# First full version of the fused graph-attention layer: five hand-synchronised engine programs over groups of four graphs, with hi/lo float32r matmuls

A Trainium2 kernel in raw Bass, reviewed for correctness before it was run.

## The reference

~~~python
import numpy as np
import jax
import jax.numpy as jnp
def _softmax(x, axis=-1):
    return jax.nn.softmax(x, axis=axis)
def _gelu(x):
    return jax.nn.gelu(x, approximate=True)
def _silu(x):
    return jax.nn.silu(x)
def _sigmoid(x):
    return jax.nn.sigmoid(x)
def _layernorm(x, axis=-1, eps=1e-05):
    m = jnp.mean(x, axis=axis, keepdims=True)
    v = jnp.var(x, axis=axis, keepdims=True)
    return (x - m) / jnp.sqrt(v + eps)
def _scatter_add(tgt, idx, src, axis=0):
    return tgt.at[idx].add(src)
def _segment_sum(src, seg, n):
    return jax.ops.segment_sum(src, seg, n)
kernel_name = 'mk_adj_seq_d1_adj_r2_b36a2c'
def setup_inputs(seed: int=0):
    np.random.seed(seed)
    _w = jnp.asarray
    def _rec_inputs():
        import jax
        import jax.numpy as jnp
        _gk = jax.random.key(seed)
        x = -0.0005207 + 1.001 * jax.random.normal(jax.random.fold_in(_gk, 1), (64, 128, 256), jnp.float32)
        _a = jax.random.bernoulli(jax.random.fold_in(_gk, 2), 0.0625, (64, 128, 128))
        adj = _a
        return (x, adj)
    x, adj = _rec_inputs()
    def _L0_gnn_setup():
        import jax, jax.numpy as jnp
        import numpy as np
        HIDDEN = 256
        HEADS = 8
        HEAD_DIM = HIDDEN // HEADS
        D_FF = 4 * HIDDEN
        NEG = -1000000000.0
        def _layernorm(x, g, b, eps=1e-05):
            mu = jnp.mean(x, axis=-1, keepdims=True)
            var = jnp.var(x, axis=-1, keepdims=True)
            return (x - mu) * jax.lax.rsqrt(var + eps) * g + b
        key = jax.random.key(seed)
        ks = jax.random.split(key, 16)
        B, S = (2, 1024)
        s = 1.0 / np.sqrt(HIDDEN)
        inp = {'x': jax.random.normal(ks[0], (B, S, HIDDEN), dtype=jnp.float32), 'adj_mask': jax.random.bernoulli(ks[1], 0.5, (B, S, S)), 'ln1_g': jnp.ones((HIDDEN,), jnp.float32), 'ln1_b': jnp.zeros((HIDDEN,), jnp.float32), 'ln2_g': jnp.ones((HIDDEN,), jnp.float32), 'ln2_b': jnp.zeros((HIDDEN,), jnp.float32), 'Wq': jax.random.uniform(ks[2], (HIDDEN, HIDDEN), jnp.float32, -s, s), 'bq': jnp.zeros((HIDDEN,), jnp.float32), 'Wk': jax.random.uniform(ks[3], (HIDDEN, HIDDEN), jnp.float32, -s, s), 'bk': jnp.zeros((HIDDEN,), jnp.float32), 'Wv': jax.random.uniform(ks[4], (HIDDEN, HIDDEN), jnp.float32, -s, s), 'bv': jnp.zeros((HIDDEN,), jnp.float32), 'Wo': jax.random.uniform(ks[5], (HIDDEN, HIDDEN), jnp.float32, -s, s), 'bo': jnp.zeros((HIDDEN,), jnp.float32), 'W1': jax.random.uniform(ks[6], (HIDDEN, D_FF), jnp.float32, -s, s), 'b1': jnp.zeros((D_FF,), jnp.float32), 'W2': jax.random.uniform(ks[7], (D_FF, HIDDEN), jnp.float32, -1.0 / np.sqrt(D_FF), 1.0 / np.sqrt(D_FF)), 'b2': jnp.zeros((HIDDEN,), jnp.float32)}
        return inp
    _L0_gnn_all = _L0_gnn_setup()
    _L0_gnn_in = {k: v for k, v in _L0_gnn_all.items() if k in ('ln1_g', 'ln1_b', 'ln2_g', 'ln2_b', 'Wq', 'bq', 'Wk', 'bk', 'Wv', 'bv', 'Wo', 'bo', 'W1', 'b1', 'W2', 'b2')}
    del _L0_gnn_all
    return {'x': x, 'adj': adj, 'L0_gnn_ln1_g': _L0_gnn_in['ln1_g'], 'L0_gnn_ln1_b': _L0_gnn_in['ln1_b'], 'L0_gnn_ln2_g': _L0_gnn_in['ln2_g'], 'L0_gnn_ln2_b': _L0_gnn_in['ln2_b'], 'L0_gnn_Wq': _L0_gnn_in['Wq'], 'L0_gnn_bq': _L0_gnn_in['bq'], 'L0_gnn_Wk': _L0_gnn_in['Wk'], 'L0_gnn_bk': _L0_gnn_in['bk'], 'L0_gnn_Wv': _L0_gnn_in['Wv'], 'L0_gnn_bv': _L0_gnn_in['bv'], 'L0_gnn_Wo': _L0_gnn_in['Wo'], 'L0_gnn_bo': _L0_gnn_in['bo'], 'L0_gnn_W1': _L0_gnn_in['W1'], 'L0_gnn_b1': _L0_gnn_in['b1'], 'L0_gnn_W2': _L0_gnn_in['W2'], 'L0_gnn_b2': _L0_gnn_in['b2']}
def reference(x, adj, L0_gnn_ln1_g, L0_gnn_ln1_b, L0_gnn_ln2_g, L0_gnn_ln2_b, L0_gnn_Wq, L0_gnn_bq, L0_gnn_Wk, L0_gnn_bk, L0_gnn_Wv, L0_gnn_bv, L0_gnn_Wo, L0_gnn_bo, L0_gnn_W1, L0_gnn_b1, L0_gnn_W2, L0_gnn_b2):
    import jax
    import jax.numpy as jnp
    def _L0_gnn_ref(x, adj_mask, ln1_g, ln1_b, ln2_g, ln2_b, Wq, bq, Wk, bk, Wv, bv, Wo, bo, W1, b1, W2, b2):
        import jax, jax.numpy as jnp
        import numpy as np
        HIDDEN = 256
        HEADS = 8
        HEAD_DIM = HIDDEN // HEADS
        D_FF = 4 * HIDDEN
        NEG = -1000000000.0
        def _layernorm(x, g, b, eps=1e-05):
            mu = jnp.mean(x, axis=-1, keepdims=True)
            var = jnp.var(x, axis=-1, keepdims=True)
            return (x - mu) * jax.lax.rsqrt(var + eps) * g + b
        B, S, H = x.shape
        nx = _layernorm(x, ln1_g, ln1_b)
        q = (nx @ Wq + bq).reshape(B, S, HEADS, HEAD_DIM)
        k = (nx @ Wk + bk).reshape(B, S, HEADS, HEAD_DIM)
        v = (nx @ Wv + bv).reshape(B, S, HEADS, HEAD_DIM)
        scores = jnp.einsum('bqhd,bkhd->bhqk', q, k) / np.sqrt(HEAD_DIM)
        scores = jnp.where(adj_mask[:, None, :, :], scores, NEG)
        attn = jax.nn.softmax(scores, axis=-1)
        out = jnp.einsum('bhqk,bkhd->bqhd', attn, v).reshape(B, S, H)
        out = out @ Wo + bo
        x = x + out
        nx = _layernorm(x, ln2_g, ln2_b)
        mlp = jax.nn.gelu(nx @ W1 + b1, approximate=False) @ W2 + b2
        return x + mlp
    x = _L0_gnn_ref(x, adj, L0_gnn_ln1_g, L0_gnn_ln1_b, L0_gnn_ln2_g, L0_gnn_ln2_b, L0_gnn_Wq, L0_gnn_bq, L0_gnn_Wk, L0_gnn_bk, L0_gnn_Wv, L0_gnn_bv, L0_gnn_Wo, L0_gnn_bo, L0_gnn_W1, L0_gnn_b1, L0_gnn_W2, L0_gnn_b2)
    return x
_drawn_inputs = setup_inputs
def setup_inputs(seed=0):
    import zlib
    import numpy as np
    out = dict(_drawn_inputs(seed))
    spreads = {'L0_gnn_ln1_g': (1.0, 0.547),
     'L0_gnn_ln1_b': (0.0, 0.1),
     'L0_gnn_ln2_g': (1.0, 0.2),
     'L0_gnn_ln2_b': (0.0, 0.382),
     'L0_gnn_bq': (0.0, 0.8),
     'L0_gnn_bk': (0.0, 0.8),
     'L0_gnn_bv': (0.0, 0.1),
     'L0_gnn_bo': (0.0, 0.1),
     'L0_gnn_b1': (0.0, 0.1),
     'L0_gnn_b2': (0.0, 0.1)}
    factors = {}
    for name, (base, spread) in spreads.items():
        noise = np.random.default_rng([zlib.crc32(name.encode()), seed]).standard_normal(out[name].shape)
        drawn = base * np.exp(spread * noise) if base else spread * noise
        out[name] = jnp.asarray(drawn.astype(out[name].dtype))
    for name, factor in factors.items():
        out[name] = (out[name] * factor).astype(out[name].dtype)
    return out
~~~

## The kernel

A first version; none has passed the check yet.

The kernel computes the whole layer (two layer norms, masked 8-head attention, exact-GELU MLP, residuals) for 64 graphs in 16 groups of four, with the MLP of group i-1 interleaved into the attention of group i. Layer-norm gains and biases are folded into the weights and the projection biases. The dense matmuls run as three float32r passes over hi/lo splits to keep fp32 accuracy. Every engine has its own program and loop, ordered only by counting semaphores whose targets are linear in the group index.

~~~python
from contextlib import ExitStack
import concourse.bass as bass
from concourse import mybir
F32 = mybir.dt.float32
F32R = mybir.dt.float32r
I32 = mybir.dt.int32
U8 = mybir.dt.uint8
ALU = mybir.AluOpType
ACT = mybir.ActivationFunctionType
P = 128
G = 4
HEADS = 8
EPS = 1e-5
MASKED = 1e30
RSQRT_GUESS = 1597463007.0
NEWTON = 3
RS_STEPS = 5 + 3 * NEWTON
BANK_COLS = 512
TA, TB, WA, WB = 4, 5, 6, 7
def wait(eng, sem, value):
    if isinstance(value, int) and value <= 0:
        return
    eng.wait_ge(sem, value)
def graph_layer(nc, x, adj, ln1_g, ln1_b, ln2_g, ln2_b, Wq, bq, Wk, bk, Wv, bv, Wo, bo, W1, b1, W2, b2, out):
    B, S, H = x.shape
    FF = W1.shape[1]
    NG = B // G
    D = H // HEADS
    KC = H // P
    FC = FF // P
    R = P // D
    TOK = G * P
    SCALE = float(D) ** -0.5
    assert S == P and D == 32 and TOK == BANK_COLS and KC == 2
    with ExitStack() as ctx:
        def sb(name, shape, dt=F32):
            return ctx.enter_context(nc.sbuf_tensor(name, shape, dt))
        def sem(name):
            return ctx.enter_context(nc.semaphore(name))
        ps = ctx.enter_context(nc.psum_tensor("ps", [P, 8, BANK_COLS], F32))
        w_hi = sb("w_hi", [P, 4, KC, H], F32R)
        w_lo = sb("w_lo", [P, 4, KC, H], F32R)
        w1_hi = sb("w1_hi", [P, KC, FF], F32R)
        w1_lo = sb("w1_lo", [P, KC, FF], F32R)
        w2_hi = sb("w2_hi", [P, FC, H], F32R)
        w2_lo = sb("w2_lo", [P, FC, H], F32R)
        stage_a = sb("stage_a", [P, 4, KC, H])
        stage_b = sb("stage_b", [P, KC, FF])
        stage_c = sb("stage_c", [P, FC, H])
        g1c, b1c, g2c, b2c = (sb(n, [P, KC]) for n in ("g1c", "b1c", "g2c", "b2c"))
        bqkv = sb("bqkv", [P, 3, KC])
        bff = sb("bff", [P, FC])
        qkv_bias = sb("qkv_bias", [P, 3, KC])
        ff_bias = sb("ff_bias", [P, FC])
        v_bias_wide = sb("v_bias_wide", [P, KC, P])
        bo_row = sb("bo_row", [P, H])
        b2_row = sb("b2_row", [P, H])
        o_bias_row = sb("o_bias_row", [P, H])
        ident = sb("ident", [P, P])
        x_in = sb("x_in", [P, G, H])
        adj_in = sb("adj_in", [P, G, S], U8)
        mask = sb("mask", [P, G, S])
        x_res = sb("x_res", [P, G, H])
        x_hat = sb("x_hat", [P, G, H])
        xT_hi = sb("xT_hi", [P, KC, TOK], F32R)
        xT_lo = sb("xT_lo", [P, KC, TOK], F32R)
        qT = sb("qT", [P, KC, TOK])
        kT = sb("kT", [P, KC, TOK])
        v_sb = sb("v_sb", [P, G, H])
        masked = sb("masked", [P, HEADS, S])
        row_max = sb("row_max", [P, HEADS])
        neg_max = sb("neg_max", [P, HEADS])
        prob = sb("prob", [P, HEADS, S])
        row_sum = sb("row_sum", [P, HEADS])
        inv_sum = sb("inv_sum", [P, HEADS])
        prob_n = sb("prob_n", [P, HEADS, S])
        pT = sb("pT", [P, HEADS, S])
        oT_hi = sb("oT_hi", [P, KC, P], F32R)
        oT_lo = sb("oT_lo", [P, KC, P], F32R)
        x2 = sb("x2", [P, G, H])
        x2_res = sb("x2_res", [P, G, H])
        x2_hat = sb("x2_hat", [P, G, H])
        x2T_hi = sb("x2T_hi", [P, KC, TOK], F32R)
        x2T_lo = sb("x2T_lo", [P, KC, TOK], F32R)
        h_f32 = sb("h_f32", [P, 2, TOK])
        h_hi = sb("h_hi", [P, FC, TOK], F32R)
        h_lo = sb("h_lo", [P, FC, TOK], F32R)
        y_out = sb("y_out", [P, G, H])
        st = [sb(f"st{n}", [P, G, 6]) for n in (1, 2)]
        mv = [sb(f"mv{n}", [P, G, 2]) for n in (1, 2)]
        neg_mu = [sb(f"neg_mu{n}", [P, G]) for n in (1, 2)]
        rstd = [sb(f"rstd{n}", [P, G]) for n in (1, 2)]
        var_eps = sb("var_eps", [P, G])
        neg_half = sb("neg_half", [P, G])
        nt = sb("nt", [P, G])
        half_bits = sb("half_bits", [P, G], I32)
        wa_in, wb_in, wc_in, vec_in = (sem(n) for n in ("wa_in", "wb_in", "wc_in", "vec_in"))
        x_loaded, adj_loaded, y_stored = (sem(n) for n in ("x_loaded", "adj_loaded", "y_stored"))
        ident_ready, bias_mm, bias_ready, wide_ready, orow_mm, orow_ready, w_ready, fold = (
            sem(n) for n in ("ident_ready", "bias_mm", "bias_ready", "wide_ready", "orow_mm", "orow_ready",
                             "w_ready", "fold"))
        pe_xT, pe_qk, pe_v, pe_score, pe_pT, pe_pv, pe_wo, pe_x2T, pe_w1, pe_w2 = (
            sem(n) for n in ("pe_xT", "pe_qk", "pe_v", "pe_score", "pe_pT", "pe_pv", "pe_wo", "pe_x2T",
                             "pe_w1", "pe_w2"))
        xT_hi_ok, qk_ok, exp_ok, x2T_hi_ok, h_f32_ok, h_hi_ok, pT_a_ok, oT_hi_ok = (
            sem(n) for n in ("xT_hi_ok", "qk_ok", "exp_ok", "x2T_hi_ok", "h_f32_ok", "h_hi_ok", "pT_a_ok",
                             "oT_hi_ok"))
        xT_lo_ok, v_ok, max_ok, neg_max_ok, inv_ok, x2T_lo_ok, h_lo_ok, pT_b_ok, oT_lo_ok, x2_ok, y_ok = (
            sem(n) for n in ("xT_lo_ok", "v_ok", "max_ok", "neg_max_ok", "inv_ok", "x2T_lo_ok", "h_lo_ok",
                             "pT_b_ok", "oT_lo_ok", "x2_ok", "y_ok"))
        stats_ok = [sem(f"stats{n}_ok") for n in (1, 2)]
        mv_ok = [sem(f"mv{n}_ok") for n in (1, 2)]
        rs_step = [sem(f"rs_step{n}") for n in (1, 2)]
        prob_n_ok, x_hat_ok, x_res_ok, x2_res_ok, x2_hat_ok, mask_ok = (
            sem(n) for n in ("prob_n_ok", "x_hat_ok", "x_res_ok", "x2_res_ok", "x2_hat_ok", "mask_ok"))
        block = ctx.enter_context(nc.Block())
        @block.sync
        def _(sp):
            def load_group(i, first_graph):
                wait(sp, x_hat_ok, i * G)
                wait(sp, x_res_ok, i * G)
                wait(sp, mask_ok, i)
                sp.dma_start(x_in[:, :, :], x[bass.ds(first_graph, G)].rearrange("g p d -> p g d")).then_inc(x_loaded, 16)
                sp.dma_start(adj_in[:, :, :], adj[bass.ds(first_graph, G)].rearrange("g p d -> p g d")).then_inc(adj_loaded, 16)
            def store_group(m, first_graph):
                for j in range(G):
                    wait(sp, y_ok, m * G + (j + 1))
                    sp.dma_start(out[bass.ds(first_graph + j, 1)].rearrange("g p d -> p (g d)"),
                                 y_out[:, j, :]).then_inc(y_stored, 16)
            for n, w in enumerate((Wq, Wk, Wv, Wo)):
                sp.dma_start(stage_a[:, n, :, :], w.rearrange("(c p) n -> p c n", p=P)).then_inc(wa_in, 16)
            load_group(0, 0)
            sp.dma_start(stage_b[:, :, :], W1.rearrange("(c p) n -> p c n", p=P)).then_inc(wb_in, 16)
            sp.dma_start(stage_c[:, :, :], W2.rearrange("(c p) n -> p c n", p=P)).then_inc(wc_in, 16)
            load_group(1, G)
            with sp.Fori(1, NG - 1) as i:
                ahead = sp.snap(i * G + G)
                behind = [sp.snap(i * G - G + j) for j in range(G)]
                load_group(i + 1, ahead)
                for j in range(G):
                    sp.wait_ge(y_ok, i * G - G + (j + 1))
                    sp.dma_start(out[bass.ds(behind[j], 1)].rearrange("g p d -> p (g d)"),
                                 y_out[:, j, :]).then_inc(y_stored, 16)
            store_group(NG - 2, (NG - 2) * G)
            store_group(NG - 1, (NG - 1) * G)
            sp.wait_ge(y_stored, 16 * B)
        @block.tensor
        def _(pe):
            def split_mm(dst, pairs):
                passes = [p for sh, sl, mh, ml in pairs for p in ((sh, mh), (sh, ml), (sl, mh))]
                for n, (s, m) in enumerate(passes):
                    last = pe.matmul(dst, s, m, start=(n == 0), stop=(n == len(passes) - 1))
                return last
            def transpose_group(src, done):
                for c in range(KC):
                    for j in range(G):
                        last = pe.transpose(ps[:, TA + c, j * P:(j + 1) * P], src[:, j, c * P:(c + 1) * P], ident[:, :])
                    last.then_inc(done, 1)
            def qkv(i):
                wait(pe, x_hat_ok, i * G + G)
                transpose_group(x_hat, pe_xT)
                wait(pe, xT_hi_ok, i * KC + KC)
                wait(pe, xT_lo_ok, i * KC + KC)
                for n in range(2):
                    for c in range(KC):
                        cols = slice(c * P, (c + 1) * P)
                        split_mm(ps[:, n * KC + c, :],
                                 [(w_hi[:, n, k, cols], w_lo[:, n, k, cols], xT_hi[:, k, :], xT_lo[:, k, :])
                                  for k in range(KC)]).then_inc(pe_qk, 1)
                wait(pe, x2_ok, i * G)
                wait(pe, y_ok, i * G - G)
                for j, bank in enumerate((WA, WB, TA, TB)):
                    rows = slice(j * P, (j + 1) * P)
                    split_mm(ps[:, bank, 0:H],
                             [(xT_hi[:, k, rows], xT_lo[:, k, rows], w_hi[:, 2, k, :], w_lo[:, 2, k, :])
                              for k in range(KC)]).then_inc(pe_v, 1)
            def scores(i, j):
                if j == 0:
                    wait(pe, qk_ok, i * 4 + 4)
                rows = slice(j * P, (j + 1) * P)
                for c in range(KC):
                    for r in range(R):
                        part = slice(r * D, (r + 1) * D)
                        last = pe.matmul(ps[:, r, c * P:(c + 1) * P], qT[part, c, rows], kT[part, c, rows],
                                         start=True, stop=True)
                last.then_inc(pe_score, 1)
            def transpose_probs(i, j):
                if j == 0:
                    wait(pe, v_ok, i * G + G)
                else:
                    wait(pe, oT_hi_ok, i * G + j)
                    wait(pe, oT_lo_ok, i * G + j)
                for c in range(KC):
                    wait(pe, prob_n_ok, i * G * KC + (j * KC + c + 1))
                    for r in range(R):
                        last = pe.transpose(ps[:, TA + c, r * P:(r + 1) * P], prob_n[:, c * R + r, :], ident[:, :])
                    last.then_inc(pe_pT, 1)
            def attend(i, j):
                wait(pe, pT_a_ok, i * G + (j + 1))
                wait(pe, pT_b_ok, i * G + (j + 1))
                for c in range(KC):
                    for r in range(R):
                        h = c * R + r
                        last = pe.matmul(ps[r * D:(r + 1) * D, TA, c * P:(c + 1) * P], v_sb[:, j, h * D:(h + 1) * D],
                                         pT[:, h, :], start=True, stop=True)
                last.then_inc(pe_pv, 1)
            def project(i, j):
                wait(pe, oT_hi_ok, i * G + (j + 1))
                wait(pe, oT_lo_ok, i * G + (j + 1))
                wait(pe, x2_ok, i * G + j)
                split_mm(ps[:, WA, 0:H], [(oT_hi[:, k, :], oT_lo[:, k, :], w_hi[:, 3, k, :], w_lo[:, 3, k, :])
                                          for k in range(KC)]).then_inc(pe_wo, 1)
            def mlp_up(m):
                wait(pe, x2_hat_ok, m * G + G)
                wait(pe, v_ok, m * G + 2 * G if not last_mlp[0] else NG * G)
                transpose_group(x2_hat, pe_x2T)
                wait(pe, x2T_hi_ok, m * KC + KC)
                wait(pe, x2T_lo_ok, m * KC + KC)
                if last_mlp[0]:
                    wait(pe, x2_ok, NG * G)
                    wait(pe, y_ok, (NG - 1) * G)
                for f in range(FC):
                    cols = slice(f * P, (f + 1) * P)
                    if f >= 2:
                        wait(pe, h_hi_ok, m * FC + (f - 1))
                    split_mm(ps[:, WA + f % 2, :],
                             [(w1_hi[:, k, cols], w1_lo[:, k, cols], x2T_hi[:, k, :], x2T_lo[:, k, :])
                              for k in range(KC)]).then_inc(pe_w1, 1)
            def mlp_down(m, j, half=None):
                rows = slice(j * P, (j + 1) * P)
                passes = [p for f in range(FC) for p in ((h_hi[:, f, rows], w2_hi[:, f, :]),
                                                         (h_hi[:, f, rows], w2_lo[:, f, :]),
                                                         (h_lo[:, f, rows], w2_hi[:, f, :]))]
                first, end = {None: (0, 3 * FC), 0: (0, 3 * FC // 2), 1: (3 * FC // 2, 3 * FC)}[half]
                if first == 0:
                    wait(pe, h_hi_ok, m * FC + FC)
                    wait(pe, h_lo_ok, m * FC + FC)
                    wait(pe, y_ok, m * G + j)
                for n in range(first, end):
                    last = pe.matmul(ps[:, WB, 0:H], *passes[n], start=(n == 0), stop=(n == 3 * FC - 1))
                if end == 3 * FC:
                    last.then_inc(pe_w2, 1)
            last_mlp = [False]
            def body(i, with_mlp):
                m = i - 1
                down = (lambda j, half=None: mlp_down(m, j, half)) if with_mlp else (lambda j, half=None: None)
                qkv(i)
                scores(i, 0)
                if with_mlp:
                    mlp_up(m)
                transpose_probs(i, 0)
                scores(i, 1)
                attend(i, 0)
                down(0)
                transpose_probs(i, 1)
                scores(i, 2)
                project(i, 0)
                attend(i, 1)
                down(1)
                transpose_probs(i, 2)
                scores(i, 3)
                project(i, 1)
                attend(i, 2)
                down(2)
                transpose_probs(i, 3)
                project(i, 2)
                down(3, 0)
                attend(i, 3)
                down(3, 1)
                project(i, 3)
            pe.wait_ge(wa_in, 64)
            pe.wait_ge(vec_in, 16 * 10)
            for n in range(3):
                for c in range(KC):
                    for k in range(KC):
                        pe.matmul(ps[:, 0, n * KC + c:n * KC + c + 1], stage_a[:, n, k, c * P:(c + 1) * P],
                                  b1c[:, k:k + 1], start=(k == 0), stop=(k == KC - 1))
            pe.wait_ge(wb_in, 16)
            for f in range(FC):
                for k in range(KC):
                    last = pe.matmul(ps[:, 0, 8 + f:9 + f], stage_b[:, k, f * P:(f + 1) * P], b2c[:, k:k + 1],
                                     start=(k == 0), stop=(k == KC - 1))
            last.then_inc(bias_mm, 1)
            pe.wait_ge(wide_ready, 1)
            for k in range(KC):
                last = pe.matmul(ps[:, 1, 0:H], v_bias_wide[:, k, :], stage_a[:, 3, k, :], start=(k == 0), stop=(k == KC - 1))
            last.then_inc(orow_mm, 1)
            pe.wait_ge(ident_ready, 2)
            pe.wait_ge(orow_ready, 1)
            pe.wait_ge(w_ready, 12)
            body(0, False)
            with pe.Fori(1, NG) as i:
                body(i, True)
            last_mlp[0] = True
            mlp_up(NG - 1)
            for j in range(G):
                mlp_down(NG - 1, j)
        @block.scalar
        def _(act):
            def copy_T(i, hi, mm_done, done):
                for c in range(KC):
                    wait(act, mm_done, i * KC + (c + 1))
                    act.copy(hi[:, c, :], ps[:, TA + c, :]).then_inc(done, 1)
            def q_k(i):
                for n, dst in enumerate((qT, kT)):
                    for c in range(KC):
                        wait(act, pe_qk, i * 4 + (n * KC + c + 1))
                        act.activation(dst[:, c, :], ps[:, n * KC + c, :], ACT.Identity,
                                       bias=qkv_bias[:, n, c:c + 1]).then_inc(qk_ok, 1)
            def exps(i, j):
                for c in range(KC):
                    wait(act, neg_max_ok, i * G * KC + (j * KC + c + 1))
                    for h in range(c * R, (c + 1) * R):
                        last = act.activation(prob[:, h, :], masked[:, h, :], ACT.Exp, bias=neg_max[:, h:h + 1],
                                              scale=SCALE, accum_out=row_sum[:, h:h + 1])
                    last.then_inc(exp_ok, 1)
            def probs_T(i, j):
                wait(act, pe_pT, i * G * KC + (j * KC + 1))
                act.copy(pT[:, 0:R, :], ps[:, TA, :].rearrange("p (h q) -> p h q", h=R)).then_inc(pT_a_ok, 1)
            def attn_hi(i, j):
                wait(act, pe_pv, i * G + (j + 1))
                act.copy(oT_hi[:, :, :], ps[:, TA, 0:KC * P].rearrange("p (c q) -> p c q", c=KC)).then_inc(oT_hi_ok, 1)
            def gelus(m):
                copy_T(m, x2T_hi, pe_x2T, x2T_hi_ok)
                for f in range(FC):
                    wait(act, pe_w1, m * FC + (f + 1))
                    if f >= 2:
                        wait(act, h_lo_ok, m * FC + (f - 1))
                    act.activation(h_f32[:, f % 2, :], ps[:, WA + f % 2, :], ACT.Gelu,
                                   bias=ff_bias[:, f:f + 1]).then_inc(h_f32_ok, 1)
                    act.activation(h_hi[:, f, :], ps[:, WA + f % 2, :], ACT.Gelu,
                                   bias=ff_bias[:, f:f + 1]).then_inc(h_hi_ok, 1)
            def body(i, with_mlp):
                copy_T(i, xT_hi, pe_xT, xT_hi_ok)
                q_k(i)
                exps(i, 0)
                if with_mlp:
                    gelus(i - 1)
                for j in range(G):
                    probs_T(i, j)
                    if j + 1 < G:
                        exps(i, j + 1)
                    attn_hi(i, j)
            for t, src in ((g1c[:, :], ln1_g), (b1c[:, :], ln1_b), (g2c[:, :], ln2_g), (b2c[:, :], ln2_b), (bqkv[:, 0, :], bq),
                           (bqkv[:, 1, :], bk), (bqkv[:, 2, :], bv), (bff[:, :], b1)):
                act.dma_start(t, src.rearrange("(c p) -> p c", p=P), allow_slow_non_contiguous=True).then_inc(vec_in, 16)
            act.dma_start(bo_row[:, :], bo.partition_broadcast(P)).then_inc(vec_in, 16)
            act.dma_start(b2_row[:, :], b2.partition_broadcast(P)).then_inc(vec_in, 16)
            act.wait_ge(bias_ready, 2)
            body(0, False)
            with act.Fori(1, NG) as i:
                body(i, True)
            gelus(NG - 1)
        @block.vector
        def _(dve):
            def stats(ln, i, j, src):
                dve.bn_stats(st[ln][:, j, :], src[:, j, :]).then_inc(stats_ok[ln], 1)
                wait(dve, stats_ok[ln], i * G + (j + 1))
                dve.bn_aggr(mv[ln][:, j, :], st[ln][:, j, :]).then_inc(mv_ok[ln], 1)
            def rsqrt_var(ln, i):
                wait(dve, mv_ok[ln], i * G + G)
                step = [0]
                def link(ins):
                    step[0] += 1
                    ins.then_inc(rs_step[ln], 1)
                    wait(dve, rs_step[ln], i * RS_STEPS + step[0])
                y = rstd[ln]
                dve.tensor_scalar(neg_mu[ln][:, :], mv[ln][:, :, 0], -1.0, None, ALU.mult).then_inc(rs_step[ln], 1)
                step[0] += 1
                link(dve.tensor_scalar(var_eps[:, :], mv[ln][:, :, 1], EPS, None, ALU.add))
                link(dve.tensor_scalar(half_bits[:, :], var_eps[:, :].bitcast(I32), 1, None, ALU.logical_shift_right))
                link(dve.tensor_scalar(y[:, :].bitcast(I32), half_bits[:, :], -1.0, RSQRT_GUESS, ALU.mult, ALU.add))
                link(dve.tensor_scalar(neg_half[:, :], var_eps[:, :], -0.5, None, ALU.mult))
                for _ in range(NEWTON):
                    link(dve.tensor_tensor(nt[:, :], y[:, :], y[:, :], ALU.mult))
                    link(dve.tensor_tensor(var_eps[:, :], nt[:, :], neg_half[:, :], ALU.mult))
                    link(dve.scalar_tensor_tensor(out=y[:, :], in0=var_eps[:, :], scalar=1.5, in1=y[:, :],
                                                  op0=ALU.add, op1=ALU.mult))
                assert step[0] == RS_STEPS
            def lo_T(i, lo, hi, hi_ok, done):
                for c in range(KC):
                    wait(dve, hi_ok, i * KC + (c + 1))
                    dve.tensor_tensor(lo[:, c, :], ps[:, TA + c, :], hi[:, c, :], ALU.subtract).then_inc(done, 1)
            def values(i):
                for j, bank in enumerate((WA, WB, TA, TB)):
                    wait(dve, pe_v, i * G + (j + 1))
                    dve.tensor_copy(v_sb[:, j, :], ps[:, bank, 0:H]).then_inc(v_ok, 1)
            def maxima(i, j):
                wait(dve, pe_score, i * G + (j + 1))
                if j == 0:
                    wait(dve, mask_ok, i + 1)
                for c in range(KC):
                    for r in range(R):
                        h = c * R + r
                        last = dve.tensor_tensor_reduce(masked[:, h, :], ps[:, r, c * P:(c + 1) * P], mask[:, j, :],
                                                        1.0, -3.0e38, ALU.add, ALU.max, row_max[:, h:h + 1])
                    last.then_inc(max_ok, 1)
                    wait(dve, max_ok, i * G * KC + (j * KC + c + 1))
                    dve.tensor_scalar(neg_max[:, c * R:(c + 1) * R], row_max[:, c * R:(c + 1) * R], -SCALE, None,
                                      ALU.mult).then_inc(neg_max_ok, 1)
            def inverse(i, j):
                wait(dve, exp_ok, i * G * KC + (j * KC + KC))
                dve.reciprocal(inv_sum[:, :], row_sum[:, :]).then_inc(inv_ok, 1)
            def probs_T(i, j):
                wait(dve, pe_pT, i * G * KC + (j * KC + KC))
                dve.tensor_copy(pT[:, R:2 * R, :], ps[:, TB, :].rearrange("p (h q) -> p h q", h=R)).then_inc(pT_b_ok, 1)
            def attn_lo(i, j):
                wait(dve, oT_hi_ok, i * G + (j + 1))
                dve.tensor_tensor(oT_lo[:, :, :], ps[:, TA, 0:KC * P].rearrange("p (c q) -> p c q", c=KC),
                                  oT_hi[:, :, :], ALU.subtract).then_inc(oT_lo_ok, 1)
            def residual(i, j):
                wait(dve, pe_wo, i * G + (j + 1))
                if j == 0:
                    wait(dve, x_res_ok, i * G + G)
                    wait(dve, x2_hat_ok, i * G)
                    wait(dve, x2_res_ok, i * G)
                dve.tensor_tensor(x2[:, j, :], ps[:, WA, 0:H], x_res[:, j, :], ALU.add).then_inc(x2_ok, 1)
                wait(dve, x2_ok, i * G + (j + 1))
                stats(1, i, j, x2)
            def gelu_lo(m):
                lo_T(m, x2T_lo, x2T_hi, x2T_hi_ok, x2T_lo_ok)
                for f in range(FC):
                    wait(dve, h_hi_ok, m * FC + (f + 1))
                    dve.tensor_tensor(h_lo[:, f, :], h_f32[:, f % 2, :], h_hi[:, f, :], ALU.subtract).then_inc(h_lo_ok, 1)
            def finish(m, j):
                wait(dve, pe_w2, m * G + (j + 1))
                wait(dve, x2_res_ok, m * G + (j + 1))
                wait(dve, y_stored, m * G * 16)
                dve.tensor_tensor(y_out[:, j, :], ps[:, WB, 0:H], x2_res[:, j, :], ALU.add).then_inc(y_ok, 1)
            def ln1_stats(i, j):
                if j == 0:
                    wait(dve, x_loaded, (i + 1) * 16)
                    wait(dve, x_hat_ok, i * G)
                stats(0, i, j, x_in)
            def body(i, with_mlp, with_next):
                m = i - 1
                lo_T(i, xT_lo, xT_hi, xT_hi_ok, xT_lo_ok)
                values(i)
                maxima(i, 0)
                inverse(i, 0)
                if with_mlp:
                    gelu_lo(m)
                for j in range(G):
                    probs_T(i, j)
                    if j + 1 < G:
                        maxima(i, j + 1)
                    attn_lo(i, j)
                    if j + 1 < G:
                        inverse(i, j + 1)
                    if j >= 1:
                        residual(i, j - 1)
                    if with_mlp:
                        finish(m, j)
                    if with_next and j < 2:
                        ln1_stats(i + 1, 2 * j)
                        ln1_stats(i + 1, 2 * j + 1)
                    if with_next and j == 2:
                        rsqrt_var(0, i + 1)
                residual(i, G - 1)
                rsqrt_var(1, i)
            for j in range(G):
                ln1_stats(0, j)
            rsqrt_var(0, 0)
            dve.wait_ge(wa_in, 64)
            dve.wait_ge(vec_in, 16 * 10)
            for n in range(3):
                for k in range(KC):
                    dve.tensor_scalar(w_hi[:, n, k, :], stage_a[:, n, k, :], g1c[:, k:k + 1], None, ALU.mult).then_inc(fold, 1)
            dve.tensor_copy(w_hi[:, 3, :, :], stage_a[:, 3, :, :]).then_inc(fold, 1)
            dve.wait_ge(fold, 7)
            for n in range(3):
                for k in range(KC):
                    dve.scalar_tensor_tensor(out=w_lo[:, n, k, :], in0=stage_a[:, n, k, :], scalar=g1c[:, k:k + 1],
                                             in1=w_hi[:, n, k, :], op0=ALU.mult, op1=ALU.subtract).then_inc(w_ready, 1)
            dve.tensor_tensor(w_lo[:, 3, :, :], stage_a[:, 3, :, :], w_hi[:, 3, :, :], ALU.subtract).then_inc(w_ready, 1)
            dve.wait_ge(bias_mm, 1)
            dve.tensor_tensor(qkv_bias[:, :, :], ps[:, 0, 0:3 * KC].rearrange("p (n c) -> p n c", n=3), bqkv[:, :, :],
                              ALU.add).then_inc(bias_ready, 1)
            dve.tensor_tensor(ff_bias[:, :], ps[:, 0, 8:8 + FC], bff[:, :], ALU.add).then_inc(bias_ready, 1)
            dve.wait_ge(bias_ready, 2)
            dve.tensor_copy(v_bias_wide[:, :, :], qkv_bias[:, 2, :].unsqueeze(2).broadcast_to([P, KC, P])).then_inc(wide_ready, 1)
            dve.wait_ge(orow_mm, 1)
            dve.tensor_tensor(o_bias_row[:, :], ps[:, 1, 0:H], bo_row[:, :], ALU.add).then_inc(orow_ready, 1)
            dve.wait_ge(wb_in, 16)
            for k in range(KC):
                dve.tensor_scalar(w1_hi[:, k, :], stage_b[:, k, :], g2c[:, k:k + 1], None, ALU.mult).then_inc(fold, 1)
            dve.wait_ge(wc_in, 16)
            for k in range(2):
                half = slice(k * FC // 2, (k + 1) * FC // 2)
                dve.tensor_copy(w2_hi[:, half, :], stage_c[:, half, :]).then_inc(fold, 1)
            dve.wait_ge(fold, 11)
            for k in range(KC):
                dve.scalar_tensor_tensor(out=w1_lo[:, k, :], in0=stage_b[:, k, :], scalar=g2c[:, k:k + 1],
                                         in1=w1_hi[:, k, :], op0=ALU.mult, op1=ALU.subtract).then_inc(w_ready, 1)
            for k in range(2):
                half = slice(k * FC // 2, (k + 1) * FC // 2)
                dve.tensor_tensor(w2_lo[:, half, :], stage_c[:, half, :], w2_hi[:, half, :], ALU.subtract).then_inc(w_ready, 1)
            dve.engine_nop().then_inc(w_ready, 1)
            body(0, False, True)
            with dve.Fori(1, NG - 1) as i:
                body(i, True, True)
            body(NG - 1, True, False)
            gelu_lo(NG - 1)
            for j in range(G):
                finish(NG - 1, j)
        @block.gpsimd
        def _(pool):
            def hold(sem, value):
                wait(pool, sem, value)
                pool.wait_ge(ident_ready, 2)
            def make_mask(i):
                hold(adj_loaded, (i + 1) * 16)
                hold(max_ok, i * G * KC)
                nc.gpsimd.tensor_scalar(mask[:, :, :], adj_in[:, :, :], MASKED, -MASKED, ALU.mult, ALU.add).then_inc(mask_ok, 1)
            def apply_ln(ln, i, dst, src, done):
                hold(rs_step[ln], (i + 1) * RS_STEPS)
                for j in range(G):
                    nc.gpsimd.tensor_scalar(dst[:, j, :], src[:, j, :], neg_mu[ln][:, j:j + 1], rstd[ln][:, j:j + 1],
                                            ALU.add, ALU.mult).then_inc(done, 1)
            def ln1(i):
                hold(pe_xT, i * KC)
                apply_ln(0, i, x_hat, x_in, x_hat_ok)
            def add_o_bias(i, j):
                wait(pool, x2_ok, i * G + (j - G + 1))
                nc.gpsimd.tensor_tensor(x_res[:, j, :], x_in[:, j, :], o_bias_row[:, :], ALU.add).then_inc(x_res_ok, 1)
            def normalise(i, j):
                wait(pool, inv_ok, i * G + (j + 1))
                for c in range(KC):
                    hs = slice(c * R, (c + 1) * R)
                    nc.gpsimd.tensor_tensor(prob_n[:, hs, :], prob[:, hs, :],
                                            inv_sum[:, hs].unsqueeze(2).broadcast_to([P, R, S]), ALU.mult).then_inc(prob_n_ok, 1)
            def add_b2(i, j):
                wait(pool, x2_ok, i * G + (j + 1))
                wait(pool, y_ok, i * G + (j - G + 1))
                nc.gpsimd.tensor_tensor(x2_res[:, j, :], x2[:, j, :], b2_row[:, :], ALU.add).then_inc(x2_res_ok, 1)
            def body(i, with_next):
                for j in range(G):
                    normalise(i, j)
                    if j >= 2:
                        add_b2(i, j - 2)
                        if with_next:
                            add_o_bias(i + 1, j - 2)
                if with_next:
                    ln1(i + 1)
                    make_mask(i + 1)
                for j in (G - 2, G - 1):
                    add_b2(i, j)
                    if with_next:
                        add_o_bias(i + 1, j)
                hold(pe_x2T, i * KC)
                apply_ln(1, i, x2_hat, x2, x2_hat_ok)
            nc.gpsimd.memset(ident[:, :], 0.0).then_inc(ident_ready, 1)
            pool.wait_ge(ident_ready, 1)
            nc.gpsimd.affine_select(out=ident[:, :], in_=ident[:, :], compare_op=ALU.not_equal, fill=1.0, base=0,
                                    pattern=[[-1, P]], channel_multiplier=1).then_inc(ident_ready, 1)
            ln1(0)
            make_mask(0)
            pool.wait_ge(orow_ready, 1)
            for j in range(G):
                add_o_bias(0, j)
            body(0, True)
            with pool.Fori(1, NG - 1) as i:
                body(i, True)
            body(NG - 1, False)
_INS = ["x", "adj"] + ["L0_gnn_" + n for n in ("ln1_g", "ln1_b", "ln2_g", "ln2_b", "Wq", "bq", "Wk", "bk", "Wv", "bv",
                                               "Wo", "bo", "W1", "b1", "W2", "b2")]
def kernel(**inputs):
    import numpy as _np
    import concourse.bacc as _bacc
    from concourse import mybir as _mybir
    from concourse.bass_utils import run_bass_kernel_spmd as _run
    nc = _bacc.Bacc("TRN2", target_bir_lowering=False, num_devices=1)
    arrays, args = {}, []
    for name in _INS:
        a = _np.ascontiguousarray(inputs[name])
        arrays[f"in_{name}"] = a
        args.append(nc.dram_tensor(f"in_{name}", a.shape, _mybir.dt.from_np(a.dtype), kind="ExternalInput").ap())
    out = nc.dram_tensor("out_0", arrays["in_x"].shape, _mybir.dt.float32, kind="ExternalOutput").ap()
    graph_layer(nc, *args, out)
    r = _run(nc, [arrays], core_ids=[0])
    return r.results[0]["out_0"]
~~~

## The check

The check is the build for the chip, then a run in the instruction-level simulator with its race detector on. The run must end, and the outputs must be finite and agree with the reference within bounds. The ways it can end:

A. it passes
B. a data race: two accesses to the same memory (SBUF, PSUM or DRAM) that nothing orders, a PSUM bank conflict among them
C. a semaphore race: a wait that different increments can meet, or an increment or clear that is not ordered with a wait and can change what the wait sees
D. deadlock or hang: instructions wait on each other for ever, whether the build finds the cycle, the simulator stops, or the run times out
E. NaN or inf turns up in an output or on the way
F. wrong values: finite, but they differ from the reference by more than the check allows
G. a read of memory that was never written or still holds another tile's data, or an access out of bounds
H. the build refuses the kernel: no space, an operand or instruction that the hardware rules do not allow, or a check of the builder such as low-precision accumulation
I. the chip stops the program with an error

## The review, before the run

**Space.** The large SBUF tensors come to about 189 KiB per partition, plus under 1 KiB of small ones. That is below the roughly 208 KiB usable. `ps` takes exactly the eight PSUM banks. There are 56 semaphores.

**Banks 0–3.** q/k are drained by ACT before `scores(i, 0)` (`wait(pe, qk_ok, i * 4 + 4)`). Later score sets follow `transpose_probs`, whose `prob_n_ok` chains back through `inverse` and `exps` to every `maxima` read. `qkv(i)` follows `xT_lo_ok`, which DVE raises after `maxima(i-1, 3)`. Row tile r always writes bank r, so no two row tiles share a bank.

**TA/TB.** In `lo_T` and `attn_lo`, ACT reads first, and DVE reads only after the `hi_ok` increment, so there the two do not read one bank together. `attend` waits for both `pT_a_ok` and `pT_b_ok`. The next transposes wait for `oT_hi_ok` and `oT_lo_ok`.

**WA/WB.** `qkv` waits for `x2_ok` at i·G and `y_ok` at (i-1)·G. `mlp_up` waits for `v_ok` at (i+1)·G. Each reuse inside the f loop waits for `h_hi_ok` of tile f-2. `project` and `mlp_down` wait for the previous residual and finish reads.

**SBUF reuse.**
- `prob` heads 4–7: ACT's `probs_T` wait covers only c=0. But `neg_max_ok` for j+1 follows DVE's wait on both halves, so `normalise` has finished reading.
- `x_in` in `add_o_bias(i+1, 0)` has no load wait of its own. Its `x2_ok` target i·G+1 is raised at DVE's j=1 step, after `ln1_stats(i+1, 0)` waited for `x_loaded` at j=0, so it is ordered.
- `x_in`, `adj_in`: `load_group` waits for `x_hat_ok`, `x_res_ok` and `mask_ok`.
- `neg_mu`/`rstd`: guarded by `x_hat_ok` and `x2_hat_ok`.
- `h_f32[0:2]` across groups: PE has waited for all `h_lo_ok` before the next `pe_x2T`.

**Counts.** `fold` is 7, then 11. `w_ready` is 7+2+2+1 = 12. `vec_in` is 10×16. `rs_step` is 5+9 = 14 per group. The loops cover groups 0–15 on every engine, and SP loads 0–15 and stores 0–15.

**Shared DMA semaphore.** `wait(dve, y_stored, m * G * 16)` runs for every j. At j=0 no store of group m can have been issued, so the target is the full sum. For j≥1 it is already met.

**Deadlock.** Tracing j=0..3 across PE, ACT, DVE and Pool, each wait is met by an earlier instruction. `down(3, 0)` needs `finish(m, 2)`, which DVE reaches at j=2. `normalise(i, 3)` sits behind `add_b2(i, 0)`, which needs only `residual(i, 0)` and `finish(m, 0)`. SP stores group i-1 after loading i+1, and `finish` needs only earlier stores.

**Same-engine reads.** DVE waits on its own semaphore between `bn_stats`/`bn_aggr`, along every rsqrt link, and between `row_max` and `neg_max`.

**Maths.** Folding the v bias through Wo is valid because softmax rows sum to 1. The three Newton steps are enough from the integer guess.

**Least trusted place.** With edge probability 1/16, about 8192·0.9375¹²⁸ ≈ 2 rows are fully masked. There every `masked` value is -1e30, and the reference gives uniform 1/128. The kernel evaluates `SCALE * masked + neg_max`, where `neg_max` is the rounded `-SCALE * row_max`. With separate roundings the sum is exactly 0 and the row is uniform. The Trainium skill's page "ScalarE: Activation LUTs" says the chip uses one fused multiply-add. The residue could then reach about 1e22, so Exp gives 0 or inf and the row becomes NaN. The result depends on how the simulator rounds the affine. Plain float32 arithmetic is the likelier model.

**Build risks.** These are the bool input landing in a `U8` tile with no cast, `rearrange("g p d -> p (g d)")` over a unit dim, matmul operands starting at partition 96, and the positional `tensor_tensor_reduce` arguments. The Trainium skill's "TensorE: Matmul & The Clock Gate" allows start partition 96. None of the others is clearly wrong.

Chances: A 0.55, B 0.06, C 0.05, D 0.05, E 0.12, F 0.04, G 0.02, H 0.10, I 0.01

Forecast: A

## The result

The version produced NaN or inf.

~~~text
NonfiniteError: inv_sum has 512 nonfinite elements, 0.78125%
~~~

## The repair

A later version passed the same check. Against the failing version:

~~~diff
--- before.py
+++ after.py
@@ -21,6 +21,11 @@
     if isinstance(value, int) and value <= 0:
         return
     eng.wait_ge(sem, value)
+def hold_for(eng, sem, value, passed):
+    if isinstance(value, int):
+        return wait(eng, sem, value)
+    eng.wait_ge(sem, value)
+    eng.sem_inc(passed, 1)
 def graph_layer(nc, x, adj, ln1_g, ln1_b, ln2_g, ln2_b, Wq, bq, Wk, bk, Wv, bv, Wo, bo, W1, b1, W2, b2, out):
     B, S, H = x.shape
     FF = W1.shape[1]
@@ -113,6 +118,7 @@
         rs_step = [sem(f"rs_step{n}") for n in (1, 2)]
         prob_n_ok, x_hat_ok, x_res_ok, x2_res_ok, x2_hat_ok, mask_ok = (
             sem(n) for n in ("prob_n_ok", "x_hat_ok", "x_res_ok", "x2_res_ok", "x2_hat_ok", "mask_ok"))
+        pool_passed, dve_passed = sem("pool_passed"), sem("dve_passed")
         block = ctx.enter_context(nc.Block())
         @block.sync
         def _(sp):
@@ -305,14 +311,14 @@
                 for n, dst in enumerate((qT, kT)):
                     for c in range(KC):
                         wait(act, pe_qk, i * 4 + (n * KC + c + 1))
-                        act.activation(dst[:, c, :], ps[:, n * KC + c, :], ACT.Identity,
-                                       bias=qkv_bias[:, n, c:c + 1]).then_inc(qk_ok, 1)
+                        act.activation(dst[:, c, :], ps[:, n * KC + c, :], ACT.Identity, bias=qkv_bias[:, n, c:c + 1],
+                                       scale=(SCALE, 1.0)[n]).then_inc(qk_ok, 1)
             def exps(i, j):
                 for c in range(KC):
                     wait(act, neg_max_ok, i * G * KC + (j * KC + c + 1))
                     for h in range(c * R, (c + 1) * R):
                         last = act.activation(prob[:, h, :], masked[:, h, :], ACT.Exp, bias=neg_max[:, h:h + 1],
-                                              scale=SCALE, accum_out=row_sum[:, h:h + 1])
+                                              accum_out=row_sum[:, h:h + 1])
                     last.then_inc(exp_ok, 1)
             def probs_T(i, j):
                 wait(act, pe_pT, i * G * KC + (j * KC + 1))
@@ -346,7 +352,7 @@
                 act.dma_start(t, src.rearrange("(c p) -> p c", p=P), allow_slow_non_contiguous=True).then_inc(vec_in, 16)
             act.dma_start(bo_row[:, :], bo.partition_broadcast(P)).then_inc(vec_in, 16)
             act.dma_start(b2_row[:, :], b2.partition_broadcast(P)).then_inc(vec_in, 16)
-            act.wait_ge(bias_ready, 2)
+            act.wait_ge(bias_ready, 3)
             body(0, False)
             with act.Fori(1, NG) as i:
                 body(i, True)
@@ -355,7 +361,7 @@
         def _(dve):
             def stats(ln, i, j, src):
                 dve.bn_stats(st[ln][:, j, :], src[:, j, :]).then_inc(stats_ok[ln], 1)
-                wait(dve, stats_ok[ln], i * G + (j + 1))
+                hold_for(dve, stats_ok[ln], i * G + (j + 1), dve_passed)
                 dve.bn_aggr(mv[ln][:, j, :], st[ln][:, j, :]).then_inc(mv_ok[ln], 1)
             def rsqrt_var(ln, i):
                 wait(dve, mv_ok[ln], i * G + G)
@@ -386,9 +392,9 @@
                     wait(dve, pe_v, i * G + (j + 1))
                     dve.tensor_copy(v_sb[:, j, :], ps[:, bank, 0:H]).then_inc(v_ok, 1)
             def maxima(i, j):
-                wait(dve, pe_score, i * G + (j + 1))
                 if j == 0:
                     wait(dve, mask_ok, i + 1)
+                hold_for(dve, pe_score, i * G + (j + 1), dve_passed)
                 for c in range(KC):
                     for r in range(R):
                         h = c * R + r
@@ -396,7 +402,7 @@
                                                         1.0, -3.0e38, ALU.add, ALU.max, row_max[:, h:h + 1])
                     last.then_inc(max_ok, 1)
                     wait(dve, max_ok, i * G * KC + (j * KC + c + 1))
-                    dve.tensor_scalar(neg_max[:, c * R:(c + 1) * R], row_max[:, c * R:(c + 1) * R], -SCALE, None,
+                    dve.tensor_scalar(neg_max[:, c * R:(c + 1) * R], row_max[:, c * R:(c + 1) * R], -1.0, None,
                                       ALU.mult).then_inc(neg_max_ok, 1)
             def inverse(i, j):
                 wait(dve, exp_ok, i * G * KC + (j * KC + KC))
@@ -478,6 +484,7 @@
                               ALU.add).then_inc(bias_ready, 1)
             dve.tensor_tensor(ff_bias[:, :], ps[:, 0, 8:8 + FC], bff[:, :], ALU.add).then_inc(bias_ready, 1)
             dve.wait_ge(bias_ready, 2)
+            dve.tensor_scalar(qkv_bias[:, 0, :], qkv_bias[:, 0, :], SCALE, None, ALU.mult).then_inc(bias_ready, 1)
             dve.tensor_copy(v_bias_wide[:, :, :], qkv_bias[:, 2, :].unsqueeze(2).broadcast_to([P, KC, P])).then_inc(wide_ready, 1)
             dve.wait_ge(orow_mm, 1)
             dve.tensor_tensor(o_bias_row[:, :], ps[:, 1, 0:H], bo_row[:, :], ALU.add).then_inc(orow_ready, 1)
@@ -506,8 +513,7 @@
         @block.gpsimd
         def _(pool):
             def hold(sem, value):
-                wait(pool, sem, value)
-                pool.wait_ge(ident_ready, 2)
+                hold_for(pool, sem, value, pool_passed)
             def make_mask(i):
                 hold(adj_loaded, (i + 1) * 16)
                 hold(max_ok, i * G * KC)
~~~

## Which parts matter

Each of these was run through the same check:

- the repair without its part at lines 358 to 358 (from `wait(dve, stats_ok[ln], i * G + (j + 1))`) of the failing version: passed the check
- only the part of the repair at lines 315 to 349 (from `scale=SCALE, accum_out=row_sum[:, h:h + 1])`) of the failing version: deadlocked ("DeadlockException: Deadlock detected! / simulate(): machine quiescent with 23 timeline(s) still parked — deadlock: /   core 0 I-1048: parked on SemWait { wait: SyncWait { sync_type: semaphore, id: 109, ant_name: Some("bias_ready"), wait_mode: sem_ge_imm, wait_value: Some(3), wait_reg: None }, receive_overhead_ns: 4 }")
- the repair without its part at lines 315 to 349 (from `scale=SCALE, accum_out=row_sum[:, h:h + 1])`) of the failing version: produced NaN or inf ("NonfiniteError: dt.float32@masked_set:[[1024, 128], [1, 128]]_acted has 128 nonfinite elements, 0.78125%")
- the repair without its part at lines 481 to 510 (from `dve.tensor_copy(v_bias_wide[:, :, :], qkv_bias[:, 2, :].unsqueeze(2).b`) of the failing version: deadlocked ("DeadlockException: Deadlock detected! / simulate(): machine quiescent with 23 timeline(s) still parked — deadlock: /   core 0 I-1048: parked on SemWait { wait: SyncWait { sync_type: semaphore, id: 109, ant_name: Some("bias_ready"), wait_mode: sem_ge_imm, wait_value: Some(3), wait_reg: None }, receive_overhead_ns: 4 }")
- only the part of the repair at lines 24 to 24 (from `def graph_layer(nc, x, adj, ln1_g, ln1_b, ln2_g, ln2_b, Wq, bq, Wk, bk`) of the failing version: produced NaN or inf, as before
- only the part of the repair at lines 116 to 309 (from `block = ctx.enter_context(nc.Block())`) of the failing version: produced NaN or inf, as before

## Why

**The fault.** Three lines carry it. `make_mask` builds the mask with `MASKED, -MASKED, ALU.mult, ALU.add`, so a masked entry is -1e30. DVE writes `neg_max` as `row_max` times `-SCALE`, rounded to fp32. ACT then evaluates Exp with `scale=SCALE` and `bias=neg_max[:, h:h + 1]`. The scaled maximum is therefore formed twice, once on each engine, and the code relies on the two results cancelling.

In a row with no edge, every score is absorbed by -1e30, so all 128 entries of `masked` equal fp32(-1e30) and so does `row_max`.

- The fp32 mantissas are 13234890 for 1e30 and 11863283 for SCALE. Their product is 157009245543870.
- Divided by 2^24 this is 9358480.307, so DVE rounds `neg_max` down by 0.307 ulp.
- The product lies between 2^97 and 2^98, so one ulp is 2^74, about 1.9e22.

If ACT does not round the product before it adds the bias, the sum is not 0 but about -5.8e21. Exp gives 0 for all 128 columns and `row_sum` is 0. `dve.reciprocal(inv_sum[:, :], row_sum[:, :])` then gives inf.

The message fits this sign. A positive residue would have made the Exp output itself inf, before the reciprocal. The check objected first at `inv_sum`. The share 0.78125% is 1/128, one partition, in keeping with one edgeless row across all heads.

**The repair.** SCALE moves to the q side:

- ACT's q copy takes `scale=(SCALE, 1.0)[n]`.
- DVE scales `qkv_bias[:, 0, :]` in place and raises `bias_ready` a third time. ACT's wait becomes `act.wait_ge(bias_ready, 3)`.
- `neg_max` uses `-1.0`, and Exp loses `scale=SCALE`.

Negation is exact and the scale is 1, so at the maximum the sum is exactly 0 under either rounding. An edgeless row gets exp(0) = 1 everywhere, a sum of 128 and uniform weights, as in the reference. This is a cure, not a silenced check.

**The runs of parts.**

- Without lines 315 to 349, Exp keeps `scale=SCALE` while `neg_max` is `-row_max`. An edgeless row gets about +8.2e29 and Exp overflows. The message reports 128 nonfinite elements, 0.78125%, which is one row of a 128 by 128 output. This confirms the edgeless row.
- Lines 116 to 309 alone include the scaled q copy, but the Exp pair is unchanged and the NaN or inf remains.
- Lines 315 to 349 alone, and the repair without lines 481 to 510, deadlock. ACT's wait for 3 stands before `body(0, False)`. DVE's setup raises `bias_ready` only at `qkv_bias` and `ff_bias`, so it ends at 2. These deadlocks come from splitting the repair and say nothing of the original fault.
- Without line 358 the check passes, so beside the rest of the repair this check does not need `hold_for` in `stats`.
- `hold_for` alone (line 24) is only a definition and changes nothing.

**Not settled.** The count of 512 does not fit the 1,024 elements of `inv_sum`; only the share does. The SCALE lines were not run as a set on their own. The `hold_for` and the reordered wait in `maxima`, and the changed `hold` on Pool, were not isolated. They play no part in the arithmetic above, but whether the check needs them is not shown.

## On a chip

It should do harm on a chip too. The Trainium skill's page "ScalarE: Activation LUTs" says the affine before the lookup is one multiply-add with a single rounding, measured on trn2, so if VectorE rounds its product to the nearest fp32, an edgeless row should meet the same residue of about -5.8e21, and its softmax sum should collapse to 0 where the reference has uniform weights. What VectorE's reciprocal returns for 0 on silicon is not shown.

## The review in hindsight

The review found the cause and named the right place, then forecast A and gave E only 0.12. The step that went wrong is "The result depends on how the simulator rounds the affine. Plain float32 arithmetic is the likelier model." Nothing shown supported separate roundings. The evidence at hand, the page it had just cited among it, said a single rounding on the chip.

It also stopped at "Exp gives 0 or inf" without working out the sign. Both constants are in the code, and multiplying their fp32 mantissas leaves a remainder of 0.307 ulp. That gives about -5.8e21, so Exp is 0, the sum is 0 and the reciprocal is inf. The same review had estimated about two edgeless rows in the input, which makes at least one such row about 0.88 likely, so this path would probably be taken.

The closing of races, counts and deadlock is not contradicted by any run: the deadlocks above arise only in partial repairs. It is not confirmed for this version either, since its run stopped at the NaN or inf and the passing versions have changed waits.

## What to carry to other kernels

When a softmax shifts by its maximum, check that the shift cancels exactly at the maximum itself. A scaled maximum rounded on one engine and recomputed inside another engine's fused affine leaves up to half an ulp, which is about 1e22 when the mask value is 1e30 and the scale is the one used here. Put the scale on q or k, its bias included, so that the shift is a plain negation, and work out the fully masked row with real fp32 numbers. When such a change adds a semaphore increment and raises a wait, the wait must not be raised without the increment: the raised wait without the increment deadlocked here.
